# A change to a kernel

A Trainium2 kernel in raw Bass. Each change is traced through the code before it is run; then its result is given, and at the end why.

## The inputs

The reference program's inputs, by name, type and shape:

~~~text
x: float32 [8, 256, 256]
ctx_1024: float32 [8, 120, 256]
mask_1x1xSxS2_ik0: int32 [1, 1, 256, 120]
L0_xattn_w_q: float32 [256, 256]
L0_xattn_w_k: float32 [256, 256]
L0_xattn_w_v: float32 [256, 256]
L0_xattn_w_o: float32 [256, 256]
L0_ffn_gate_w: float32 [256, 64]
L0_ffn_shared_gate_w: float32 [256, 1]
L0_ffn_shared_gate_up_w: float32 [256, 1024]
L0_ffn_shared_down_w: float32 [512, 256]
L0_ffn_expert_gate_up_w: float32 [64, 256, 256]
L0_ffn_expert_down_w: float32 [64, 128, 256]
L1_xattn_W_q: float32 [256, 256]
L1_xattn_b_q: float32 [256]
L1_xattn_W_k: float32 [256, 256]
L1_xattn_b_k: float32 [256]
L1_xattn_W_v: float32 [256, 256]
L1_xattn_b_v: float32 [256]
L1_xattn_W_o: float32 [256, 256]
L1_xattn_b_o: float32 [256]
L1_ffn_gate_weight: float32 [32, 256]
L1_ffn_gate_bias: float32 [32]
L1_ffn_w_gate: float32 [32, 256, 128]
L1_ffn_w_up: float32 [32, 256, 128]
L1_ffn_w_down: float32 [32, 128, 256]
L1_ffn_shared_w_gate: float32 [256, 128]
L1_ffn_shared_w_up: float32 [256, 128]
L1_ffn_shared_w_down: float32 [128, 256]
L1_ffn_anchor_w_gate: float32 [16, 256, 64]
L1_ffn_anchor_w_up: float32 [16, 256, 64]
L1_ffn_anchor_w_down: float32 [16, 64, 256]
~~~

## The kernel

This version passes the check below. Parts that the changes do not touch are left out, as marked.

~~~python
import numpy as np
import concourse.bass as bass
from concourse import mybir
from contextlib import ExitStack
F32 = mybir.dt.float32
I32 = mybir.dt.int32
U32 = mybir.dt.uint32
ALU = mybir.AluOpType
ACT = mybir.ActivationFunctionType
AX = mybir.AxisListType
P = 128
D = 256
NT = 16
NB = 8
SK = 120
H = 16
ROW = 280
E0 = 64
CAP = 128
R1 = 32
NA = 16
E1 = R1 + NA
T1 = 128
TA = 32
K0 = 8
K1 = 7
NEW = 24
BIG = 65536.0
SEG = 17
DUM = R1 * SEG
SEG_A = DUM + 1
DUM_A = SEG_A + NA * SEG
BIG1 = 131072.0
OFF = 30000.0
NEG = -3.0e38
EPS = 1e-5
NTL = T1 + TA
AHEAD, EVERY = 48, 4
NU = 2 * NT
LEAD = 9
NR = 33856
def constants():
    p = np.arange(P, dtype=np.float32)[:, None]
    j = np.arange(P, dtype=np.float32)[None, :]
    t = np.arange(NT, dtype=np.float32)[None, :, None] * P + p[:, :, None]
    k = np.arange(8, dtype=np.float32)[None, None, :]
    parts = [
# ... lines 48 to 67 left out
def tile_order():
    order, anchors = list(range(AHEAD)), list(range(T1, NTL))
    for i in range(AHEAD, T1):
        order.append(i)
        if (i + 1 - AHEAD) % EVERY == 0:
            order.append(anchors.pop(0))
    return order + anchors
ORDER = tile_order()
ROUTED = ORDER.index(T1 - 1) + 1
FIRST_A = ORDER.index(T1)
class Once:
    def __init__(self, engine, sems):
        self.engine, self.sems, self.had = engine, sems, {}
    def wait_ge(self, name, n):
        if n > self.had.get(name, 0):
            self.engine.wait_ge(self.sems[name], n)
            self.had[name] = n
class Chain:
    def __init__(self, sem):
        self.sem, self.n = sem, 0
    def up(self):
        self.n += 1
        return self.sem, 1
WNAMES = ["wq0", "wk0", "wv0", "wo0", "wq1", "wk1", "wv1", "wo1"]
SIGNALS = (
# ... lines 93 to 96 left out
    + [f"yl{i}" for i in range(3)] + [f"w1_{i}" for i in range(8)] + [f"wa_{i}" for i in range(4)]
    + ["pad_s", "pad_a"] + [f"yf{i}" for i in range(4)] + [f"ya{i}" for i in range(4)]
    + ["p_z", "p_va", "p_set", "p_y", "p_xc"]
    + ["s_kt", "s_tr", "s_q", "s_v", "s_s", "s_t", "s_o", "s_wo", "s_h2t", "s_rt", "s_ps"]
# ... lines 101 to 104 left out
    + ["d_sum", "d_ri", "d_as", "d_add", "d_xt", "d_wc", "d_di", "d_ac", "d_va", "d_kt", "d_bq", "d_xc", "d_tot", "d_pad", "d_cnt"]
    + ["d_tab", "d_te", "d_xf", "d_out"]
)
def build(nc, a, out):
    place = constants()[1]
    ncst = sum(n for _, n in place.values())
    buf0 = nc.dram_tensor("buf0", [E0 * P, ROW], F32)
    buf1 = nc.dram_tensor("buf1", [(DUM_A + 1) * P, ROW], F32)
    yb0 = nc.dram_tensor("yb0", [2048 * K0, D], F32)
    yb1 = nc.dram_tensor("yb1", [2048 * 6, D], F32)
    yba = nc.dram_tensor("yba", [2048, D], F32)
    x_d = a["x"].rearrange("b s d -> (b s) d").rearrange("(n p) d -> p n d", p=P)
    out_d = out.rearrange("b s d -> (b s) d").rearrange("(n p) d -> p n d", p=P)
    with ExitStack() as ctx:
        def sb(name, shape, dt=F32):
            return ctx.enter_context(nc.sbuf_tensor(name, shape, dt))
        PS = ctx.enter_context(nc.psum_tensor("PS", [P, 8, 512], F32))
        C = sb("C", [P, ncst])
        def cst(name):
            o, n = place[name]
            return C[:, o:o + n]
        ident, upper, ones = cst("ident"), cst("upper"), cst("ones")
        X = sb("X", [P, NT, D])
        H2T = sb("H2T", [P, 2, NT * P])
        WS1 = sb("WS1", [P, 768])
        BX = sb("BX", [P, 4, ROW])
        XT = sb("XT", [P, 3, 2, P])
        SL = sb("SL", [P, 2, P])
        AC = sb("AC", [P, 3, P])
        AT = sb("AT", [P, 2, P])
        YT = sb("YT", [P, 3, D])
        DF = sb("DF", [P, 4])
        WC = sb("WC", [P, 8])
        DI = sb("DI", [P, NTL], I32)
        TE = sb("TE", [P, NTL])
        TI = sb("TI", [P, NTL], I32)
        JK = sb("JK", [P, 2, 2, 8])
        SS_ = sb("SS_", [P, 2, 512])
        AS_ = sb("AS_", [P, 4, 512])
        BO = sb("BO", [1, D])
        BQK = sb("BQK", [P, 4])
        GB = sb("GB", [P, R1])
        WR1 = sb("WR1", [P, 2, R1])
        SIG = sb("SIG", [P, NT])
        ST = sb("ST", [P, 4, 2, 6])
        MV = sb("MV", [P, 4, 2, 2])
        NW = sb("NW", [P, 4, 2, 2])
        MX = sb("MX", [P, 3, 8])
        BKM = sb("BKM", [P, 2])
        T2_ = sb("T2_", [P, 4, 64])
        KEY = sb("KEY", [P, 4, 64])
        SUM = sb("SUM", [P, 2, 64])
        M8 = sb("M8", [P, 4, 8])
        G8 = sb("G8", [P, 4, 4, 8])
        GS = sb("GS", [P, 4, 16])
        R8 = sb("R8", [P, 4, 2, 8])
        IX = sb("IX", [P, 4, 8], U32)
        AX1 = sb("AX1", [P, 4, 1], U32)
        EW8 = sb("EW8", [P, 4, 8])
        SC1 = sb("SC1", [P, 4, 8])
        RI = sb("RI", [P, 6, 8], I32)
        K8 = sb("K8", [P, 4, 8])
        Z = sb("Z", [P, ROW])
        TU = sb("TU", [P, NTL], I32)
        PAD = sb("PAD", [P, E1], I32)
        TOT = sb("TOT", [P, E1])
        TIL = sb("TIL", [P, E1])
        CUM = sb("CUM", [P, E1])
        CNT = sb("CNT", [P, 8])
        CMP = sb("CMP", [P, E1])
        CNTG = sb("CNTG", [P, 4, 4])
        R = sb("R", [P, NR])
        at = [0]
        def reg(n):
            at[0] += n
            return R[:, at[0] - n:at[0]]
        CT = reg(1920).rearrange("p (c n) -> p c n", c=2)
        for_l0 = at[0]
        CAPM = reg(2 * SK).rearrange("p (n k) -> p n k", n=2)
        MSK = reg(2 * SK).rearrange("p (n k) -> p n k", n=2).bitcast(I32)
        MF = reg(2 * SK).rearrange("p (n k) -> p n k", n=2)
        LG = reg(256).rearrange("p (s e) -> p s e", s=4)
        WR0 = reg(130).rearrange("p (c n) -> p c n", c=2)
        ring = at[0]
        reg(for_l0 + 2048 - ring)
        YLA = reg(4096)
        KALL = reg(3840).rearrange("p (c b e k) -> p c b e k", c=2, b=NB, e=2)
        AW0R = reg(4 * 512)
        AW0 = AW0R.rearrange("p (w c n) -> p w c n", w=4, c=2)
        VAR = reg(NB * 512)
        VA = VAR.rearrange("p (b g e n) -> p b g e n", b=NB, g=8, e=2)
        VAQ = VAR.rearrange("p (b g q d) -> p b g q d", b=NB, g=8, q=4)
        YL = [YLA[:, 0:2048], YLA[:, 2048:4096], AW0R]
        lo = at[0]
        HH = reg(2 * 512).rearrange("p (s n d) -> p s n d", s=2, n=2)
        HT = reg(2 * 512).rearrange("p (s c t) -> p s c t", s=2, c=2)
        QT = reg(2 * 512).rearrange("p (s c t) -> p s c t", s=2, c=2)
        SM = reg(3 * 960).rearrange("p (s h k) -> p s h k", s=3, h=8)
        PT = reg(4 * 512).rearrange("p (s h t) -> p s h t", s=4, h=4)
        CXT = reg(2 * 256).rearrange("p (s c t) -> p s c t", s=2, c=2)
        RCT = reg(2 * 256).rearrange("p (s n) -> p s n", s=2)
        HR = reg(6 * ROW).rearrange("p (s n) -> p s n", s=6)
        BV = reg(D)
        RP = reg(256).rearrange("p (s e) -> p s e", s=4)
        SEL = reg(256).rearrange("p (s e) -> p s e", s=4)
        EQ = reg(12 * R1).rearrange("p (s n) -> p s n", s=2)
        T1_ = reg(256).rearrange("p (s e) -> p s e", s=4)
        SG0R = reg(2048)
        SG0 = SG0R.rearrange("p (c n) -> p c n", c=2)
        AW1 = SG0R.rearrange("p (w c n) -> p w c n", w=4, c=2)
        SD0 = reg(1024).rearrange("p (c n) -> p c n", c=4)
        assert at[0] <= NR
        EWR = [R[:, for_l0 + 2048 + 768 * i:for_l0 + 2816 + 768 * i] for i in range(NEW)]
        W1 = R[:, 0:24576].rearrange("p (e n) -> p e n", e=R1)
        WA = R[:, 24576:28672].rearrange("p (l n) -> p l n", l=NA)
        WD = R[0:64, 28672:32768].rearrange("p (l n) -> p l n", l=NA)
        YF = R[:, 0:NT * 1536].rearrange("p (s n) -> p s n", s=NT)
        YA = R[:, 24576:24576 + NT * D].rearrange("p (s n) -> p s n", s=NT)
        CM3 = SG0R[:, 0:E1 * 16].rearrange("p (e j) -> p e j", j=16)
        PADF = SG0R[:, E1 * 16:E1 * 17]
        sg1 = WS1[:, 0:256].rearrange("p (c n) -> p c n", c=2)
        su1 = WS1[:, 256:512].rearrange("p (c n) -> p c n", c=2)
        sd1 = WS1[:, 512:768]
        yv0 = yb0.rearrange("(t k) d -> t (k d)", k=K0)
        yv1 = yb1.rearrange("(t k) d -> t (k d)", k=6)
        yva = yba.rearrange("(n p) d -> p n d", p=P)
        buf1t = buf1.rearrange("(u p) r -> u p r", p=P)
        S = {name: ctx.enter_context(nc.semaphore(name)) for name in SIGNALS}
        def chunks(name):
            return a[name].rearrange("(c p) n -> p c n", p=P)
        def aw(l, i):
            return (AW1 if l else AW0)[:, i, :, :]
        def ps_scores(u, half):
            return PS[:, (2 * u + half) % 3, :].rearrange("p (h k) -> p h k", k=P)[:, :, 0:SK]
        spot = {}
        def misc(*key):
            return PS[:, spot[key], 0:256]
        def two(ap):
            return ap.rearrange("p (c t) -> p c t", c=2)
        def mm(e, out_, pairs):
            for i, (left, right) in enumerate(pairs):
                m = e.matmul(out_, left, right, start=(i == 0), stop=(i == len(pairs) - 1))
            return m
        def tr2(e, out_, src):
            e.transpose(out_[:, 0:128], src[:, 0:128], ident)
            return e.transpose(out_[:, 128:256], src[:, 128:256], ident)
        def pause(n):
            for _ in range(n):
                yield
        def step(active):
            for g in list(active):
                if next(g, "end") == "end":
                    active.remove(g)
        def width(i):
            return P if ORDER[i] < T1 else 64
        def scattered(w, l, n):
            if l or n >= 0:
                s = n % 6
                w.wait_ge(f"sc{s}", (n // 6 + 1) * 128 if l == 0 else (3 if s < 4 else 2) * 128 + (n // 6 + 1) * 112)
        def waits_x(w, l, n):
            if l == 0:
                w.wait_ge(f"l_x{n // 4}", 16)
            elif n in (0, 2):
                w.wait_ge("d_xc", n // 2 + 1)
            else:
                w.wait_ge("p_xc", 1 if n == 1 else n - 1)
        def sweep(l, main, prepare, finish, first, behind, each=None):
            active = [first] if first is not None else []
            for u in range(-LEAD, NU + 2):
                if u % 4 == (-LEAD) % 4 and (u + LEAD) // 4 < NB:
                    active.append(prepare((u + LEAD) // 4))
                for slot in range(6):
                    main(u, slot)
                    if slot == 4 and u % 2 and 0 <= u - 2 < NU:
                        active.append(finish((u - 2) // 2, active))
                    step(active)
                    if u >= NU - 5 and slot % 2:
                        step(active)
                if each is not None and u > -LEAD + 1:
                    each()
            active.extend(behind)
            while active:
                step(active)
        block = ctx.enter_context(nc.Block())
        @block.tensor
        def _(e):
            w = Once(e, S)
            def attention(l, behind, ready):
                wq, wk, wv, wo = (aw(l, i) for i in range(4))
                turns = [5, 7]
                reader = {}
                def bank(*key, sem, n):
                    b = turns.pop(0)
                    turns.append(b)
                    if b in reader:
                        w.wait_ge(*reader[b])
                    reader[b] = (sem, n)
                    spot[(l,) + key] = b
                    return PS[:, b, 0:256]
# ... lines 304 to 317 left out
                def values_out(b):
                    w.wait_ge(f"l_{WNAMES[4 * l + 2]}", 16)
                    m = bank("v", b, sem="d_v", n=8 * l + b + 1)
                    mm(e, m[0:SK, :], [(CT[:, k, b * SK:b * SK + SK], wv[:, k, :]) for k in range(2)]).then_inc(S["s_v"], 1)
                for b in range(NB):
                    values_out(b)
                def prepare(b):
# ... lines 325 to 427 left out
                def main(u, slot):
                    v, ahead = u - 1, 0 <= u + 1 < NU
                    if slot == 1 and 0 <= u - 2 < NU:
                        values(u - 2)
                    elif slot == 2 and 0 <= v < NU:
                        turn(v, 0)
                    elif slot == 3:
                        if 0 <= v < NU:
                            turn(v, 1)
                        if ahead:
                            scores(u + 1)
                done = set()
                def tables():
                    while NT - 1 not in done:
                        yield
                    yield from pause(4)
                    w.wait_ge("d_sum", 33)
                    m = bank("tot", sem="d_tot", n=1)
                    mm(e, m[:, 0:E1], [(ones, SUM[:, 0, 0:E1])]).then_inc(S["s_tot"], 1)
                    yield from pause(8)
                    w.wait_ge("d_cnt", 4)
                    bank("tab", sem="d_tab", n=1)
                    m = PS[:, spot[1, "tab"], :]
                    for o, col in ((0, 3), (NTL, 2)):
                        e.matmul(m[:, o:o + T1], CNT[:, col:col + 1].broadcast_to([P, P]), ident, start=True, stop=True)
                        x = e.matmul(m[:, o + T1:o + NTL], CNT[:, col + 4:col + 5].broadcast_to([P, P]), ident[:, 0:TA],
                                     start=True, stop=True)
                    x.then_inc(S["s_tab"], 1)
                sweep(l, main, prepare, finish, None, behind + ([tables()] if l else []))
            def shared(l, nchunk, gate, up, down, ready):
                k = 0
                for g in range(4):
                    while any(4 * g + j not in ready for j in range(4)):
                        yield
                    rhs = [H2T[:, c, g * 512:g * 512 + 512] for c in range(2)]
                    w.wait_ge("a_h2t", 16 * l + 4 * g + 4)
                    if l == 0:
                        w.wait_ge("l_s0", 32)
                        w.wait_ge("d_cap", 64)
                        w.wait_ge("a_pt", 64)
                    else:
                        w.wait_ge("l_small", 128)
                        w.wait_ge("a_ex", 128)
                        w.wait_ge("a_pt", 96)
                        w.wait_ge("d_pt", 32)
                    w.wait_ge("d_cx", 16 * l + 16)
                    z0 = k
                    for i in range(nchunk):
                        ws = k % 2
                        if k > 1:
                            w.wait_ge("d_as", 16 * l + k - 1)
                        mm(e, PS[:, 2 * ws, :], [(gate(c, i), rhs[c]) for c in range(2)])
                        mm(e, PS[:, 2 * ws + 1, :], [(up(c, i), rhs[c]) for c in range(2)]).then_inc(S["s_gu"], 1)
                        k += 1
                        yield from pause(6)
                    for j in range(4):
                        n, bk = 4 * g + j, (4, 6)[j % 2]
                        w.wait_ge("d_as", 16 * l + k)
                        if n > 1:
                            w.wait_ge("d_add", 16 * l + n - 1)
                        mm(e, PS[:, bk, 0:256],
                           [(AS_[:, (z0 + i) % 4, j * P:j * P + P], down(i)) for i in range(nchunk)]).then_inc(S["s_dn"], 1)
                        yield from pause(3)
# ... lines 491 to 493 left out
            def turn_rows(i):
                j = i if i < E0 else i - E0
                w.wait_ge(f"bx{j % 4}", 16 * ((0 if i < E0 else 16) + j // 4 + 1))
                if j > 1:
                    w.wait_ge("d_xt", i - 1)
                tr2(e, PS[:, j % 2, 0:256], BX[:, j % 4, 0:D]).then_inc(S["s_ta"], 1)
# ... lines 500 to 531 left out
            regs = {}
            for i in range(NTL + 3):
                if i < NTL:
                    regs[i] = e.value_load(TI[0:1, ORDER[i]:ORDER[i] + 1], min_val=0, max_val=(R1 if ORDER[i] < T1 else NA) - 1)
                    turn_rows(E0 + i)
                if 0 <= i - 1 < NTL:
                    j, wd = i - 1, width(i - 1)
                    w.wait_ge("d_xt", E0 + j + 1)
# ... lines 540 to 551 left out
                    x.then_inc(S["s_g"], 1)
                if 0 <= i - 2 < NTL:
                    j, wd = i - 2, width(i - 2)
                    w.wait_ge("d_ac", E0 + j + 1)
                    if j > 1:
                        w.wait_ge("a_at", j - 1)
                    e.transpose(PS[0:wd, 6 + j % 2, 0:P], AC[:, j % 2, 0:wd], ident).then_inc(S["s_t2"], 1)
                if 0 <= i - 3 < NTL:
                    j, wd = i - 3, width(i - 3)
                    w.wait_ge("a_at", j + 1)
# ... lines 562 to 567 left out
        def _(e):
            w = Once(e, S)
            def w_load(i):
                dst, src, sem = (AW1 if i > 3 else AW0)[:, i % 4, :, :], chunks(WNAMES[i]), S["l_" + WNAMES[i]]
                if i % 4 < 3:
                    e.dma_start(dst, src).then_inc(sem, 16)
                else:
                    e.dma_start(dst[:, 0, :], src[:, 0, :]).then_inc(sem, 16)
                    e.dma_start(dst[0:64, 1, :], src[64:P, 1, :]).then_inc(sem, 16)
                    e.dma_start(dst[64:P, 1, :], src[0:64, 1, :]).then_inc(sem, 16)
            def x_load(i):
                e.dma_start(X[:, 4 * i:4 * i + 4, :], x_d[:, 4 * i:4 * i + 4, :]).then_inc(S[f"l_x{i}"], 16)
# ... lines 580 to 598 left out
            def w1_load(g):
                es = slice(4 * g, 4 * g + 4)
                for k in range(2):
                    for o, nm in enumerate(("w1g", "w1u")):
                        e.dma_start(W1[:, es, k * 256 + o * P:k * 256 + o * P + P],
                                    a[nm][es, k * P:k * P + P, :].rearrange("e p n -> p e n")).then_inc(S[f"w1_{g}"], 16)
                e.dma_start(W1[:, es, 512:768], a["w1d"][es].rearrange("e p n -> p e n")).then_inc(S[f"w1_{g}"], 16)
            def e0_load(i):
                s = i % NEW
                if 5 <= i < NEW:
                    w.wait_ge("s_s", 64)
                    w.wait_ge("s_o", 32)
                    w.wait_ge("s_wo", 16)
                if i >= NEW:
                    w.wait_ge("s_y", i - NEW + 1)
                e.dma_start(EWR[s][:, 0:512].rearrange("p (c n) -> p c n", c=2),
                            a["egu"][i].rearrange("(c p) n -> p c n", p=P)).then_inc(S[f"ew{s // 2}"], 16)
                e.dma_start(EWR[s][:, 512:768], a["ed"][i]).then_inc(S[f"ew{s // 2}"], 16)
            for i in range(NEW):
                e0_load(i)
            def bx0_load(i):
                if i >= 4:
                    w.wait_ge("s_ta", i - 3)
                    w.wait_ge("d_wc", i - 3)
                e.dma_start(BX[:, i % 4, :], buf0[i * P:i * P + P, :]).then_inc(S[f"bx{i % 4}"], 16)
            for i in range(NT - 6, NT):
                scattered(w, 0, i)
            for i in range(4):
                bx0_load(i)
            w.wait_ge("s_dn", 16)
            for i in range(4, 8):
                w_load(i)
            for i in range(E0 + 3):
                if i + 4 < E0:
                    bx0_load(i + 4)
                if 0 <= i - 3 and i - 3 + NEW < E0:
                    e0_load(i - 3 + NEW)
            def yl_loads():
                for s in range(3):
                    w.wait_ge(f"yt{s}", 16 * ((E0 - s + 2) // 3))
                for n in range(3):
                    e.dma_start(YL[n % 3], yv0[n * P:n * P + P, :]).then_inc(S[f"yl{n % 3}"], 16)
                for n in range(NT):
                    if n + 3 < NT:
                        waits_x(w, 1, n)
                        e.dma_start(YL[n % 3], yv0[(n + 3) * P:(n + 4) * P, :]).then_inc(S[f"yl{n % 3}"], 16)
                waits_x(w, 1, 0)
                waits_x(w, 1, 2)
                waits_x(w, 1, NT - 1)
                w.wait_ge("s_v", 16)
                for g in range(2):
                    w1_load(g)
            yl_loads()
            w.wait_ge("s_wo", 32)
            w.wait_ge("s_o", 64)
            w.wait_ge("s_s", 128)
            for g in range(2, 6):
                w1_load(g)
            def pad(x):
                w.wait_ge("d_pad", 1)
                r = e.value_load(PAD[0:1, x:x + 1], min_val=0, max_val=DUM_A * P)
                e.dma_start(buf1[bass.ds(r, P), :], Z[:, :]).then_inc(S["pad_s"], 16)
            for x in range(16):
                pad(x)
            def bx1_load(i):
                w.wait_ge("d_tab", 1)
                r = e.value_load(TU[0:1, ORDER[i]:ORDER[i] + 1], min_val=0, max_val=DUM_A)
                if i == 0:
                    for n in range(NT - 6, NT):
                        scattered(w, 1, n)
                    w.wait_ge("z_dum", 32)
                if i < 16:
                    w.wait_ge("pad_s", 16 * 16)
                elif i == 16:
                    w.wait_ge("pad_s", 16 * 24)
                    w.wait_ge("pad_a", 16 * 8)
                elif i == FIRST_A:
                    w.wait_ge("pad_s", 16 * 40)
                if i >= 4:
                    w.wait_ge("s_ta", E0 + i - 3)
                    w.wait_ge("d_wc", E0 + i - 3)
                else:
                    w.wait_ge("s_ta", E0)
                    w.wait_ge("d_wc", E0)
                e.dma_start(BX[:, i % 4, :], buf1t[bass.ds(r, 1), :, :].rearrange("a p r -> (a p) r")).then_inc(
                    S[f"bx{i % 4}"], 16)
            def yf_load(n):
                if n == 0:
                    w.wait_ge("s_y", E0 + ROUTED)
                    for s in range(3):
                        w.wait_ge(f"yt{s}", 16 * ((E0 + ROUTED - s + 2) // 3))
                e.dma_start(YF[:, n, :], yv1[n * P:n * P + P, :]).then_inc(S[f"yf{n % 4}"], 16)
            for i in range(4):
                bx1_load(i)
            for i in range(NTL + 3):
                if i < 8:
                    pad(16 + 2 * i)
                if i + 4 < NTL:
                    bx1_load(i + 4)
                if 10 <= i < 26:
                    pad(22 + i)
            for n in range(NT):
                if n >= 4:
                    w.wait_ge("d_xf", n - 3)
                yf_load(n)
            w.wait_ge("s_y", E0 + NTL)
            for s in range(3):
                w.wait_ge(f"yt{s}", 16 * ((E0 + NTL - s + 2) // 3))
            for g in range(4):
                e.dma_start(YA[:, 4 * g:4 * g + 4, :], yva[:, 4 * g:4 * g + 4, :]).then_inc(S[f"ya{g}"], 16)
        @block.gpsimd
        def _(e):
            w = Once(e, S)
            e.memset(Z[:, :], 0.0).then_inc(S["p_z"], 1)
            e.memset(VAR, 0.0).then_inc(S["p_va"], 1)
            e.memset(SUM[:, :, :], 0.0).then_inc(S["p_set"], 1)
            e.memset(R8[:, :, :, :], NEG).then_inc(S["p_set"], 1)
            e.memset(GS[:, :, :], NEG).then_inc(S["p_set"], 1)
            def scatter(l, n):
                w.wait_ge("d_ri", 16 * l + n + 1)
                w.wait_ge("a_d", 16 * l + n + 1)
                if l == 0:
                    w.wait_ge("z_b0", 16 * 8)
                for k in range(K1 if l else K0):
                    keep_pace(l)
                    e.indirect_dma_start(
                        out=(buf1 if l else buf0)[:, :], out_offset=bass.IndirectOffsetOnAxis(
                            ap=RI[:, n % 6, k:k + 1].bitcast(U32), axis=0),
                        in_=HR[:, n % 6, :], in_offset=None,
                        bounds_check=((DUM_A + 1) if l else E0) * P - 1, oob_is_err=False).then_inc(S[f"sc{n % 6}"], 16)
                    yield from pause(1 + k % 2)
            at_now = [0, 0]
            def main(u, slot):
                at_now[:] = [u, slot]
            def keep_pace(l):
                u, slot = at_now
                if 0 <= u < NU:
                    if l == 0:
                        w.wait_ge(("d_cap", "d_cap", "d_mx", "d_mx", "a_ex", "a_ex")[slot], 2 * u + (1, 2, 1, 2, 2, 2)[slot])
                    else:
                        w.wait_ge(("d_mx", "a_ex", "d_mx", "a_ex", "a_ex", "a_ex")[slot], 64 + 2 * u + (1, 1, 2, 2, 2, 2)[slot])
            def finish_of(l):
                def finish(n, active):
                    yield from pause(59 if l else 57)
                    yield from scatter(l, n)
                return finish
            def nothing(*_):
                yield
            sweep(0, main, nothing, finish_of(0), None, [])
            def put_back(i, yb, bound):
                w.wait_ge("a_yt", i + 1)
                w.wait_ge("d_di", i + 1)
                j = i if i < E0 else i - E0
                e.indirect_dma_start(
                    out=yb[:, :], out_offset=bass.IndirectOffsetOnAxis(ap=DI[:, j:j + 1].bitcast(U32), axis=0),
                    in_=YT[:, i % 3, :], in_offset=None, bounds_check=bound, oob_is_err=False).then_inc(S[f"yt{i % 3}"], 16)
            w.wait_ge("z_y0", 16 * 16)
            for i in range(E0):
                put_back(i, yb0, 2048 * K0 - 1)
            def y_add():
                for n in range(NT):
                    if n not in (0, 2):
                        yl = YL[n % 3]
                        w.wait_ge(f"yl{n % 3}", 16 * (n // 3 + 1))
                        e.tensor_tensor(yl[:, 0:1024], yl[:, 0:1024], yl[:, 1024:2048], ALU.add).then_inc(*py.up())
                        for wd in (512, 256):
                            w.wait_ge("p_y", py.n)
                            e.tensor_tensor(yl[:, 0:wd], yl[:, 0:wd], yl[:, wd:2 * wd], ALU.add).then_inc(*py.up())
                        w.wait_ge("p_y", py.n)
                        w.wait_ge("d_add", 16)
                        e.tensor_tensor(X[:, n, :], X[:, n, :], yl[:, 0:256], ALU.add).then_inc(S["p_xc"], 1)
                    yield from pause(7)
            py = Chain(S["p_y"])
            sweep(1, main, nothing, finish_of(1), y_add(), [])
            for i in range(NTL):
                yb, bound = (yb1, 2048 * 6 - 1) if ORDER[i] < T1 else (yba, 2047)
                put_back(E0 + i, yb, bound)
        @block.scalar
        def _(e):
# ... lines 778 to 787 left out
            def clear_one():
                if cleared[0] < len(places):
                    flat, r0 = places[cleared[0]]
                    cleared[0] += 1
                    wd = flat.shape[2]
                    e.dma_start(flat[:, r0:r0 + 8, :], Z[:, 0:wd].unsqueeze(1).broadcast_to([P, 8, wd])).then_inc(
                        S["z_b0" if cleared[0] <= 8 else "z_y0"], 16)
# ... lines 795 to 807 left out
                def rstd(s, m, sem):
                    ve, rs = NW[:, s, 0, 0:m], NW[:, s, 1, 0:m]
                    e.activation(ve, ve, ACT.Ln).then_inc(*own.up())
                    w.wait_ge("a_own", own.n)
                    e.activation(rs, ve, ACT.Exp, scale=-0.5).then_inc(S[sem], 1)
# ... lines 813 to 836 left out
                def exps(u, half):
                    z = u % 3
                    src = SM[:, z, 4 * half:4 * half + 4, :] if l == 0 else ps_scores(u, half)
                    w.wait_ge("d_mx", 64 * l + 2 * u + half + 1)
                    if l and u > 2:
                        w.wait_ge("s_t", 64 + 2 * (u - 3) + half + 1)
                    for i in range(4):
                        h = 4 * half + i
                        x = e.activation(SM[:, z, h, :], src[:, i, :], ACT.Exp, bias=MX[:, z, h:h + 1])
                    x.then_inc(S["a_ex"], 1)
                def turned(u, half):
                    r = 2 * (u % 2) + half
                    w.wait_ge("s_t", 64 * l + 2 * u + half + 1)
                    if u > 1:
                        w.wait_ge("s_o", 32 * l + u - 1)
                    e.copy(PT[0:SK, r, :, :], PS[0:SK, 3 + half, :].rearrange("p (h t) -> p h t", h=4)).then_inc(S["a_pt"], 1)
                def rest(n):
                    s = n % 2
                    w.wait_ge("s_o", 32 * l + 2 * n + 2)
                    if n > 1:
                        w.wait_ge("d_cx", 16 * l + n - 1)
                    e.activation(RCT[:, s, :], PS[:, 6, 256:512], ACT.Ln).then_inc(*own.up())
                    w.wait_ge("a_own", own.n)
                    e.activation(RCT[:, s, :], RCT[:, s, :], ACT.Exp, scale=-1.0).then_inc(S["a_rc"], 1)
# ... lines 861 to 905 left out
            def shared(l, nchunk, ready):
                k = 0
                for g in range(4):
                    while any(4 * g + j not in ready for j in range(4)):
                        yield
                    for i in range(nchunk):
                        ws = k % 2
                        yield from pause(3)
                        w.wait_ge("s_gu", (0, 16)[l] + k + 1)
                        if k > 1:
                            w.wait_ge("d_as", (0, 16)[l] + k - 1)
                        e.activation(SS_[:, ws, :], PS[:, 2 * ws, :], ACT.Silu).then_inc(S["a_ss"], 1)
                        k += 1
                        yield from pause(3)
                    yield from pause(12)
# ... lines 921 to 924 left out
            def yt_out(i):
                j = i if i < E0 else i - E0
                w.wait_ge("s_y", i + 1)
                w.wait_ge("d_wc", i + 1)
                if i > 2:
                    w.wait_ge(f"yt{i % 3}", 16 * (i // 3))
                e.activation(YT[:, i % 3, :], PS[:, 4 + j % 2, 0:256], ACT.Copy, scale=WC[:, j % 8:j % 8 + 1]).then_inc(
                    S["a_yt"], 1)
# ... lines 933 to 944 left out
            def pad(x):
                w.wait_ge("d_pad", 1)
                r = e.value_load(PAD[0:1, x:x + 1], min_val=0, max_val=DUM_A * P)
                e.dma_start(buf1[bass.ds(r, P), :], Z[:, :]).then_inc(S["pad_a"], 16)
            def w1_load(g, first):
                es = slice(4 * g + first, 4 * g + first + 2)
                for k in range(2):
                    for o, nm in enumerate(("w1g", "w1u")):
                        e.dma_start(W1[:, es, k * 256 + o * P:k * 256 + o * P + P],
                                    a[nm][es, k * P:k * P + P, :].rearrange("e p n -> p e n")).then_inc(S[f"w1_{g}"], 16)
                e.dma_start(W1[:, es, 512:768], a["w1d"][es].rearrange("e p n -> p e n")).then_inc(S[f"w1_{g}"], 16)
            def wa_load(g):
                ls = slice(4 * g, 4 * g + 4)
                for k in range(2):
                    for o, nm in enumerate(("wag", "wau")):
                        e.dma_start(WA[:, ls, k * P + o * 64:k * P + o * 64 + 64],
                                    a[nm][ls, k * P:k * P + P, :].rearrange("l p n -> p l n")).then_inc(S[f"wa_{g}"], 16)
                e.dma_start(WD[:, ls, :], a["wad"][ls].rearrange("l p n -> p l n")).then_inc(S[f"wa_{g}"], 16)
            w.wait_ge("d_tab", 1)
            w.wait_ge("s_wo", 32)
            w.wait_ge("d_ri", 32)
            for i in range(NTL + 3):
                if i < 16 and i % 2:
                    pad(16 + i)
                if i in (0, 3, 6, 9):
                    w1_load(6 + i // 6, 2 * (i // 3 % 2))
                if i in (18, 22, 26, 30):
                    wa_load((i - 18) // 4)
                if 0 <= i - 1 < NTL:
                    j, wd = i - 1, width(i - 1)
                    w.wait_ge("s_g", E0 + j + 1)
                    if j > 1:
                        w.wait_ge("d_ac", E0 + j - 1)
                    e.activation(SL[:, j % 2, 0:wd], PS[:, 2 + j % 2, 0:wd], ACT.Silu).then_inc(S["a_sl"], 1)
                if 0 <= i - 2 < NTL:
                    j, wd = i - 2, width(i - 2)
                    w.wait_ge("s_t2", j + 1)
                    if j > 1:
                        w.wait_ge("s_y", E0 + j - 1)
                    e.copy(AT[0:wd, j % 2, :], PS[0:wd, 6 + j % 2, 0:P]).then_inc(S["a_at"], 1)
                if 0 <= i - 3 < NTL:
                    yt_out(E0 + i - 3)
            for g in range(4):
# ... lines 988 to 991 left out
        def _(e):
# ... lines 993 to 1002 left out
            def attention(l, route, rows, first, behind, ready, xc):
# ... lines 1004 to 1012 left out
                def values_in(b):
                    m = misc(l, "v", b)[0:SK, :].rearrange("p (g e d) -> p g e d", g=8, e=2)
                    w.wait_ge("s_v", 8 * l + b + 1)
                    if l == 0:
                        w.wait_ge("p_va", 1)
                        e.tensor_copy(VAQ[0:SK, b, :, 0:4:3, :], m).then_inc(S["d_v"], 1)
                    else:
                        w.wait_ge("d_va", 1)
                        e.tensor_tensor(VAQ[0:SK, b, :, 0:4:3, :], m, BV[0:SK, :].rearrange("p (g e d) -> p g e d", g=8, e=2),
                                        ALU.add).then_inc(S["d_v"], 1)
                for b in range(NB):
                    values_in(b)
                def stats(ns, s):
# ... lines 1026 to 1056 left out
                def cap(u, half):
                    n, z = u // 2, u % 3
                    w.wait_ge("s_s", 2 * u + half + 1)
                    if u > 2:
                        w.wait_ge("s_t", 2 * (u - 3) + half + 1)
                    e.scalar_tensor_tensor(
                        out=SM[:, z, 4 * half:4 * half + 4, :], in0=ps_scores(u, half), scalar=-1.0e9,
                        in1=CAPM[:, n % 2, :].unsqueeze(1).broadcast_to([P, 4, SK]),
                        op0=ALU.max, op1=ALU.min).then_inc(S["d_cap"], 1)
                def highest(u, half):
                    z, hs = u % 3, slice(4 * half, 4 * half + 4)
                    if l == 0:
                        w.wait_ge("d_cap", 2 * u + half + 1)
                    else:
                        w.wait_ge("s_s", 64 + 2 * u + half + 1)
                    if u > 2:
                        w.wait_ge("a_ex", 64 * l + 2 * (u - 3) + half + 1)
                    e.tensor_reduce(MX[:, z, hs], ps_scores(u, half) if l else SM[:, z, hs, :], AX.X, ALU.max,
                                    negate=True).then_inc(S["d_mx"], 1)
                def turned(u):
                    w.wait_ge("s_t", 64 + 2 * u + 2)
                    if u > 1:
                        w.wait_ge("s_o", 32 + u - 1)
                    e.tensor_copy(PT[0:SK, 2 * (u % 2) + 1, :, :], PS[0:SK, 4, :].rearrange("p (h t) -> p h t", h=4)).then_inc(
                        S["d_pt"], 1)
                def divide(n):
                    s = n % 2
                    w.wait_ge("a_rc", 16 * l + n + 1)
                    w.wait_ge("s_o", 32 * l + 2 * n + 2)
                    if n > 1:
                        w.wait_ge("s_wo", 16 * l + n - 1)
                    e.tensor_tensor(CXT[:, s, :, :], two(PS[:, 6, 0:256]), two(RCT[:, s, :]), ALU.mult).then_inc(S["d_cx"], 1)
# ... lines 1089 to 1122 left out
            def shared(l, nchunk, ready, add):
                k = 0
                for g in range(4):
                    while any(4 * g + j not in ready for j in range(4)):
                        yield
                    for i in range(nchunk):
                        ws, z = k % 2, k % 4
                        yield from pause(3)
                        w.wait_ge("a_ss", (0, 16)[l] + k + 1)
                        w.wait_ge("s_gu", (0, 16)[l] + k + 1)
                        if nchunk * (g - (2 if nchunk == 1 else 0)) + i >= 4 or l:
                            w.wait_ge("s_dn", max(0, 16 * l + (4 * g if nchunk == 4 else 4 * (g - 3))))
                        e.tensor_tensor(AS_[:, z, :], SS_[:, ws, :], PS[:, 2 * ws + 1, :], ALU.mult).then_inc(S["d_as"], 1)
                        k += 1
                        yield from pause(3)
                    for j in range(4):
                        n = 4 * g + j
                        yield from pause(3)
                        w.wait_ge("s_dn", 16 * l + n + 1)
                        add(n, (4, 6)[j % 2])
# ... lines 1143 to 1178 left out
            def rows0(n):
                s, k = n % 4, n % 2
                PO = misc(0, "ps", n)[:, 0:64]
# ... lines 1182 to 1200 left out
            def add0(n, bank):
                e.scalar_tensor_tensor(out=X[:, n, :], in0=PS[:, bank, 0:256], scalar=SIG[:, n:n + 1], in1=X[:, n, :],
                                       op0=ALU.mult, op1=ALU.add).then_inc(S["d_add"], 1)
# ... lines 1204 to 1207 left out
            def matches(i, scalar):
                j = i if i < E0 else i - E0
                ids, dd, ww = (BX[:, j % 4, o:o + 8] for o in (256, 264, 272))
                e.scalar_tensor_tensor(out=JK[:, j % 2, 0, :], in0=ids, scalar=scalar, in1=dd, op0=ALU.is_equal, op1=ALU.mult,
                                       accum_out=DF[:, j % 4:j % 4 + 1]).then_inc(*dv.up())
                t = dv.n
                if j > 7:
                    w.wait_ge("a_yt", i - 7)
                e.scalar_tensor_tensor(out=JK[:, j % 2, 1, :], in0=ids, scalar=scalar, in1=ww, op0=ALU.is_equal, op1=ALU.mult,
                                       accum_out=WC[:, j % 8:j % 8 + 1]).then_inc(S["d_wc"], 1)
                w.wait_ge("dv", t)
                e.tensor_scalar(DI[:, j:j + 1], DF[:, j % 4:j % 4 + 1], OFF, None, ALU.add).then_inc(S["d_di"], 1)
            def xt_copy(i):
                j = i if i < E0 else i - E0
                w.wait_ge("s_ta", i + 1)
                if j > 2:
                    w.wait_ge("s_g", i - 2)
                e.tensor_copy(XT[:, j % 3, :, :], two(PS[:, j % 2, 0:256])).then_inc(S["d_xt"], 1)
# ... lines 1226 to 1249 left out
            def y_add():
                for n in range(NT):
                    if n in (0, 2):
                        yl = YL[n % 3]
                        w.wait_ge(f"yl{n % 3}", 16 * (n // 3 + 1))
                        e.tensor_tensor(yl[:, 0:1024], yl[:, 0:1024], yl[:, 1024:2048], ALU.add).then_inc(*dv.up())
                        for wd in (512, 256):
                            w.wait_ge("dv", dv.n)
                            e.tensor_tensor(yl[:, 0:wd], yl[:, 0:wd], yl[:, wd:2 * wd], ALU.add).then_inc(*dv.up())
                        w.wait_ge("dv", dv.n)
                        w.wait_ge("d_add", 16)
                        e.tensor_tensor(X[:, n, :], X[:, n, :], yl[:, 0:256], ALU.add).then_inc(S["d_xc"], 1)
                    xc.add(n)
                    yield from pause(7)
# ... lines 1264 to 1376 left out
            def rows1(n):
                s, k = n % 4, n % 2
                PO = misc(1, "ps", n)[:, 0:E1]
                w.wait_ge("s_ps", 16 + n + 1)
                e.tensor_tensor(T2_[:, s, 0:E1], cst("nb1"), PO, ALU.subtract).then_inc(S["d_ps"], 1)
                w.wait_ge("d_sum", 17 + n)
                w.wait_ge("d_sel", 16 + n + 1)
                e.tensor_tensor(SUM[:, 1 - k, 0:E1], SUM[:, k, 0:E1], SEL[:, s, 0:E1], ALU.add).then_inc(S["d_sum"], 1)
                yield
                w.wait_ge("d_ps", 16 + n + 1)
                e.tensor_tensor(KEY[:, s, 0:E1], SEL[:, s, 0:E1], T2_[:, s, 0:E1], ALU.mult).then_inc(*dv.up())
                t = dv.n
                yield
                w.wait_ge("dv", t)
                e.max(K8[:, s, :], KEY[:, s, 0:E1]).then_inc(*dv.up())
                t = dv.n
                yield
                w.wait_ge("dv", t)
                e.tensor_scalar(RI[:, n % 6, :], K8[:, s, :], -1.0, BIG1, ALU.mult, ALU.add).then_inc(S["d_ri"], 1)
                pos_done.add(n)
            def add1(n, bank):
                e.tensor_tensor(X[:, n, :], PS[:, bank, 0:256], X[:, n, :], ALU.add).then_inc(S["d_add"], 1)
            def tables():
                while NT - 1 not in pos_done:
                    yield
                w.wait_ge("s_tot", 1)
                e.tensor_copy(TOT[:, :], misc(1, "tot")[:, 0:E1]).then_inc(S["d_tot"], 1)
                yield
                w.wait_ge("d_tot", 1)
                w.wait_ge("s_wo", 32)
                e.tensor_tensor(PADF[:, :], TOT[:, :], cst("nb1"), ALU.subtract).then_inc(*dv.up())
                yield
                w.wait_ge("dv", dv.n)
                e.tensor_scalar(PAD[:, :], PADF[:, :], BIG1, None, ALU.add).then_inc(S["d_pad"], 1)
                e.tensor_tensor(CM3, TOT[:, :].unsqueeze(2).broadcast_to([P, E1, 16]),
                                cst("step").unsqueeze(1).broadcast_to([P, E1, 16]), ALU.is_gt).then_inc(*dv.up())
                yield
                w.wait_ge("dv", dv.n)
                e.tensor_reduce(TIL[:, :], CM3, AX.X, ALU.add).then_inc(*dv.up())
                yield
                w.wait_ge("dv", dv.n)
                two_ = ((slice(0, R1), R1 - 1, 0, DUM), (slice(R1, E1), NA - 1, SEG_A, DUM_A))
                for es, top, lowest, dummy in two_:
                    e.tensor_tensor_scan(CUM[:, es], ones[:, 0:es.stop - es.start], TIL[:, es], 0.0, ALU.mult, ALU.add).then_inc(
                        *dv.up())
                yield
                w.wait_ge("dv", dv.n)
                w.wait_ge("d_pad", 1)
                part = cst("part")
                for i, (es, top, lowest, dummy) in enumerate(two_):
                    c = CNT[:, 4 * i:4 * i + 4]
                    e.tensor_scalar(CMP[:, es], CUM[:, es], part, 0.0, ALU.is_le, ALU.add, accum_out=c[:, 0:1]).then_inc(*dv.up())
                    e.scalar_tensor_tensor(out=PADF[:, es], in0=CUM[:, es], scalar=part, in1=TIL[:, es], op0=ALU.is_le,
                                           op1=ALU.mult, accum_out=c[:, 1:2]).then_inc(*dv.up())
                    yield
                w.wait_ge("dv", dv.n)
                for i, (es, top, lowest, dummy) in enumerate(two_):
                    c = CNT[:, 4 * i:4 * i + 4]
                    e.tensor_scalar(c[:, 2:3], c[:, 0:1], float(SEG), c[:, 1:2], ALU.mult, ALU.subtract).then_inc(*dv.up())
                    w.wait_ge("dv", dv.n)
                    e.tensor_scalar(c[:, 2:3], c[:, 2:3], part, float(lowest), ALU.add, ALU.add).then_inc(*dv.up())
                    w.wait_ge("dv", dv.n)
                    e.tensor_scalar(c[:, 2:3], c[:, 2:3], float(dummy), None, ALU.min).then_inc(S["d_cnt"], 1)
                    e.tensor_scalar(c[:, 3:4], c[:, 0:1], float(top), None, ALU.min).then_inc(S["d_cnt"], 1)
                    yield
                w.wait_ge("s_tab", 1)
                m = PS[:, spot[1, "tab"], :]
                e.tensor_copy(TI[:, :], m[:, 0:NTL]).then_inc(*dv.up())
                e.tensor_copy(TE[:, 0:T1], m[:, 0:T1]).then_inc(*dv.up())
                e.tensor_scalar(TE[:, T1:NTL], m[:, T1:NTL], float(R1), None, ALU.add).then_inc(*dv.up())
                e.tensor_copy(TU[:, :], m[:, NTL:2 * NTL]).then_inc(S["d_tab"], 1)
            ready1 = set()
            attention(1, route1, rows1, y_add(), [shared(1, 1, ready1, add1), tables()], ready1, xc)
            def yf_add(n):
                yl = YF[:, n, :]
                w.wait_ge(f"yf{n % 4}", 16 * (n // 4 + 1))
                e.tensor_tensor(yl[:, 0:768], yl[:, 0:768], yl[:, 768:1536], ALU.add).then_inc(*dv.up())
                t = dv.n
                w.wait_ge("dv", t)
                w.wait_ge("d_add", 32)
                e.tensor_tensor(X[:, n, :], X[:, n, :], yl[:, 512:768], ALU.add).then_inc(*dv.up())
                e.tensor_tensor(yl[:, 0:256], yl[:, 0:256], yl[:, 256:512], ALU.add).then_inc(*dv.up())
                w.wait_ge("dv", dv.n)
                e.tensor_tensor(X[:, n, :], X[:, n, :], yl[:, 0:256], ALU.add).then_inc(S["d_xf"], 1)
            w.wait_ge("d_tab", 1)
            for i in range(NTL + 3):
                if i < NTL:
                    xt_copy(E0 + i)
                    w.wait_ge(f"bx{i % 4}", 16 * (16 + i // 4 + 1))
                    matches(E0 + i, TE[:, ORDER[i]:ORDER[i] + 1])
                if 0 <= i - 1 < NTL:
                    j, wd = i - 1, width(i - 1)
                    w.wait_ge("a_sl", E0 + j + 1)
                    if j > 1:
                        w.wait_ge("s_t2", j - 1)
                    e.tensor_tensor(AC[:, j % 2, 0:wd], SL[:, j % 2, 0:wd], PS[:, 2 + j % 2, wd:2 * wd], ALU.mult).then_inc(
                        S["d_ac"], 1)
            for n in range(NT):
                yf_add(n)
            for g in range(4):
                ns = slice(4 * g, 4 * g + 4)
                w.wait_ge(f"ya{g}", 16)
                w.wait_ge("d_xf", 4 * g + 4)
                e.tensor_tensor(X[:, ns, :], X[:, ns, :], YA[:, ns, :], ALU.add).then_inc(S["d_out"], 1)
def kernel(**inputs):
    import concourse.bacc as _bacc
    from concourse.bass_utils import run_bass_kernel_spmd as _run
    g = {k: np.asarray(v) for k, v in inputs.items()}
    c = np.ascontiguousarray
    arrays = {
        "x": g["x"],
        "cst": constants()[0],
        "ctxT": c(g["ctx_1024"].reshape(NB * SK, D).T),
        "mask": c(g["mask_1x1xSxS2_ik0"].reshape(256, SK)),
        "wq0": c(g["L0_xattn_w_q"].T), "wk0": c(g["L0_xattn_w_k"].T),
        "wv0": c(g["L0_xattn_w_v"].T), "wo0": c(g["L0_xattn_w_o"].T),
        "wq1": g["L1_xattn_W_q"], "wk1": g["L1_xattn_W_k"],
        "wv1": g["L1_xattn_W_v"], "wo1": g["L1_xattn_W_o"],
        "bqk": np.concatenate([g["L1_xattn_b_q"].reshape(2, P).T, g["L1_xattn_b_k"].reshape(2, P).T], 1),
        "bv": g["L1_xattn_b_v"], "bo": g["L1_xattn_b_o"],
        "gate0": np.concatenate([g["L0_ffn_gate_w"], g["L0_ffn_shared_gate_w"]], 1),
        "sgu0": g["L0_ffn_shared_gate_up_w"], "sd0": g["L0_ffn_shared_down_w"],
        "egu": g["L0_ffn_expert_gate_up_w"], "ed": g["L0_ffn_expert_down_w"],
        "gate1": c(g["L1_ffn_gate_weight"].T), "gbias": g["L1_ffn_gate_bias"],
        "w1g": g["L1_ffn_w_gate"], "w1u": g["L1_ffn_w_up"], "w1d": g["L1_ffn_w_down"],
        "sg1": g["L1_ffn_shared_w_gate"], "su1": g["L1_ffn_shared_w_up"], "sd1": g["L1_ffn_shared_w_down"],
        "wag": g["L1_ffn_anchor_w_gate"], "wau": g["L1_ffn_anchor_w_up"], "wad": g["L1_ffn_anchor_w_down"],
    }
    nc = _bacc.Bacc("TRN2", target_bir_lowering=False, num_devices=1)
    feed, args = {}, {}
    for name, v in arrays.items():
        v = np.ascontiguousarray(v)
        feed["in_" + name] = v
        args[name] = nc.dram_tensor("in_" + name, v.shape, mybir.dt.from_np(v.dtype), kind="ExternalInput").ap()
    out = nc.dram_tensor("out_0", (NB, 256, D), F32, kind="ExternalOutput").ap()
    build(nc, args, out)
    r = _run(nc, [feed], core_ids=[0])
    return r.results[0]["out_0"]
~~~

## The check

Each version is built for the chip and then run in the instruction-level simulator with its race detector on. The run must end, and the outputs must be finite and agree with the reference within bounds. A version can fail by a data race, a semaphore race, a deadlock, NaN or inf, wrong values, a read of memory that it has not written, or a refusal by the build. The simulator fills memory that was never written with NaN and refuses most reads of bytes that still belong to an earlier tile. The race detector takes semaphore waits and drains, with what follows from them, as order. Queue order serves between TensorE's matmuls and transposes, except in the row-tile case below; on another engine it does not order a compute instruction's write after an earlier compute instruction's read, whatever the distance. It also counts as data races, when nothing orders them, two engines on one PSUM bank and 32-partition quadrant, reads included; two matmuls from different row tiles of one tiling mode into one bank and quadrant; and two Pool instructions in which different Q7 cores both read or both write the same 16 partitions, the cores being counted from each operand's start partition. A wait on an engine's compute instruction covers its earlier compute instructions. Most reads of SBUF or PSUM bytes last written under another tensor's name are refused, padding included.

## Change 1, to the kernel above

~~~diff
--- before.py
+++ after.py
@@ -1471,7 +1471,9 @@
                         w.wait_ge("s_t2", j - 1)
                     e.tensor_tensor(AC[:, j % 2, 0:wd], SL[:, j % 2, 0:wd], PS[:, 2 + j % 2, wd:2 * wd], ALU.mult).then_inc(
                         S["d_ac"], 1)
-            for n in range(NT):
+                if ROUTED + 6 <= i:
+                    yf_add(i - ROUTED - 6)
+            for n in range(NTL + 3 - ROUTED - 6, NT):
                 yf_add(n)
             for g in range(4):
                 ns = slice(4 * g, 4 * g + 4)
~~~

### Trace

1. The diff has two hunks in effect, both in the vector block, at and after its layer-1 expert loop.
 - Inside `for i in range(NTL + 3)`, after the `d_ac` product, it adds `if ROUTED + 6 <= i: yf_add(i - ROUTED - 6)`. This touches `YF`, `X`, semaphores `yf0..yf3`, `d_add`, `dv` and `d_xf`.
 - The tail loop becomes `for n in range(NTL + 3 - ROUTED - 6, NT)`, calling the same function on fewer tiles.
 No shape, pool or PSUM bank changes.

2. Constants come first. `tile_order` gives 0..47, then tiles 48..127 with an anchor after every fourth, so anchors follow 51, 55, ..., 127. Before tile 127 stand 127 routed tiles and 19 anchors, so `ORDER.index(127)` is 146 and `ROUTED = 147`. `NTL = 128 + 32 = 160`, and the loop runs i = 0..162.
 The new condition is true from i = 153. It gives n = 0 at 153, n = 5 at 158 and n = 9 at 162. The tail starts at 163 - 147 - 6 = 10 and runs to 15. Each n occurs exactly once and in order, so coverage and the `d_xf` count of 16 are unchanged.

3. What does vector wait for at i = 153? `yf_add(0)` begins with `w.wait_ge(f"yf{n % 4}", 16 * (n // 4 + 1))`, that is `yf0 >= 16`. The printed increment is in `yf_load`: `e.dma_start(YF[:, n, :], ...).then_inc(S[f"yf{n % 4}"], 16)`. That runs on the queue that also holds `bx1_load`.

4. Where does `yf_load(0)` stand on that queue? The code is `for i in range(NTL + 3): ... if i + 4 < NTL: bx1_load(i + 4) ...`, and only after it `for n in range(NT): ... yf_load(n)`. So every `bx1_load` up to tile 159 has to be issued before `yf_load(0)`. The engine executes its own waits in program order, so an unmet wait in `bx1_load` holds the later loads back.

5. Which counts do the last `bx1_load` calls need? For i >= 4 the lines are `w.wait_ge("s_ta", E0 + i - 3)` and `w.wait_ge("d_wc", E0 + i - 3)`.
 - Tile 4 needs `d_wc >= 65`, which is the match of layer-1 tile 0.
 - Tile 100 needs 161, the match of tile 97.
 - Tile 157 needs 218, tile 158 needs 219 and tile 159 needs 220.
 `d_wc` is raised once per `matches`, and layer 0 contributes 64, in line with the `d_wc >= E0` wait for the first four layer-1 loads.

6. What has vector supplied when it reaches the new call? In trip 153 it runs `xt_copy(E0 + 153)` and `matches(E0 + 153, ...)` first, since 153 < 160. That makes `d_wc` 64 + 154 = 218. The product for j = 152 follows, and then `yf_add(0)`.
 The loader can pass tile 157 at 218. At tile 158 it needs 219, which only `matches(E0 + 154)` supplies. That instruction stands in vector trip 154, behind the `yf0` wait.

7. Could the conditions clear some other way? `yf_load(0)` itself asks for `s_y >= E0 + 147` and the `yt` counts. The tensor and gpsimd queues could supply these, since tile 146's down product comes in tensor trip 149. That does not help, because the loader never gets that far.
 The scalar parts printed contain no `yf` load. Its lines 933 to 944 and 988 to 991 are left out, and nothing printed points to a second source. A second source would also upset the existing `16 * (n // 4 + 1)` counts.
 The cycle is therefore closed: vector waits for `yf0`, the loader waits for `d_wc >= 219`, and `d_wc` waits for vector's next trip.

8. Does the offset of 6 help? It gives vector a distance from the last routed tile, but the loader's order is tied to tile 159. It would need `matches` of tile 156 issued first (`d_wc >= 220` strictly needs only tile 155). The first trip at which a `yf_add` could be met is thus 155, and the new call sits at 153, two trips too early. The shortfall holds on every schedule, since all quantities are counts.

9. Remaining places. `YF` for n = 0..9 overlays `W1`, whose readers are the routed expert products. `yf_load(0)` waits for `s_y >= E0 + ROUTED`, so these are finished. The writes `X[:, n, :]` wait for `d_add >= 32`, and operands and engine are the same as in the tail. The `dv` chain is raised only by vector, and each `yf_add` takes its counts from the chain when called. Nothing here fails before the cycle.

10. Weighing. The one fault found is the circular wait between vector trip 153 and the loader's `bx1_load(158)`, certain on every schedule. No data is touched by the moved additions before it, because the `yf0` wait comes first. The forecast is a deadlock.

Verdict before the run: it deadlocks (chance of passing: 3 in 100).

### Result

The version deadlocked.

~~~text
DeadlockException: Deadlock detected!
simulate(): machine quiescent with 6 timeline(s) still parked — deadlock:
  Core 0: DVE waits for SP, SP waits for DVE.
  Core 0: DVE is stuck at I-25148 (TensorTensor, kernel.py:1453): yf0 (Sem164) is 0 and must be >= 16. SP I-13622 (DMACopy, kernel.py:690) would add 16, but comes 10 instructions after I-26400, where SP is stuck; 3 more instructions would add to it.
  Core 0: SP is stuck at I-26400 (FusedRegOps, just before kernel.py:683): d_wc (Sem234) is 218 and must be >= 219. DVE I-25161 (TensorScalarPtr, kernel.py:1216) would add 1, but comes 8 instructions after I-25148, where DVE is stuck; 5 more instructions would add to it.
  Core 0: PE is stuck at I-25979 (FusedRegOps, just before kernel.py:549): d_xt (Sem233) is 218 and must be >= 219. DVE I-25157 (TensorCopy, kernel.py:1225) would add 1, but comes 6 instructions after I-25148, where DVE is stuck; 5 more instructions would add to it.
  Core 0: ACT is stuck at I-19406 (EventSemaphore, just before kernel.py:978): s_g (Sem191) is 218 and must be >= 219. PE I-9810 (Matmult, kernel.py:549) would add 1, but comes 3 instructions after I-25979, where PE is stuck; 5 more instructions would add to it.
  Core 0: PL is stuck at I-15754 (EventSemaphore, just before kernel.py:752): a_yt (Sem213) is 216 and must be >= 217. ACT I-19413 (Activation, kernel.py:931) would add 1, but comes 4 instructions after I-19406, where ACT is stuck; 7 more instructions would add to it.
~~~

## Trying a fix

Steps 6 and 8 found this: the DVE line waits for `yf0` >= 16, the SP line has `d_wc` 218 against 219. `bx1_load(159)` needs 220, supplied by `matches` in vector trip 155. The first `yf_add` must therefore stand at `NTL - 5`, with the tail starting at 8.

~~~diff
--- before.py
+++ after.py
@@ -1472,7 +1472,7 @@
                     e.tensor_tensor(AC[:, j % 2, 0:wd], SL[:, j % 2, 0:wd], PS[:, 2 + j % 2, wd:2 * wd], ALU.mult).then_inc(
                         S["d_ac"], 1)
-                if ROUTED + 6 <= i:
-                    yf_add(i - ROUTED - 6)
-            for n in range(NTL + 3 - ROUTED - 6, NT):
+                if NTL - 5 <= i:
+                    yf_add(i - NTL + 5)
+            for n in range(8, NT):
                 yf_add(n)
             for g in range(4):
~~~

At trip 155 vector has raised `d_wc` to 220 and `d_xt` to 220 before it waits for `yf0`, so the loader passes `bx1_load(159)` and reaches `yf_load(0)`. Its `s_y` and `yt` counts concern tile 146 and need no later vector trip. Trips 155 to 162 take n = 0 to 7, the tail 8 to 15. The left-out tensor and scalar lines are the remaining risk, a small one, because their order among the trips is unchanged. Chance of passing: 92 in 100.

The patched version passed the check.

The run confirms that no deadlock remains with the first `yf_add` at trip 155; the patched version was not run on a chip. The patch cures the fault and gives up two additions in the loop, eight instead of ten. "must therefore stand at `NTL - 5`" is too strong: with the loader's order kept, 155 is the earliest trip, and later ones serve too. That order on SP is another place to mend, not tried here.

## Why change 1 failed

The code decides the case: each queue executes its waits in order, so a wait must not stand in front of an instruction that its own producer's queue still needs before it can raise the awaited count. In the kernel before the change, `yf_add` came after all 163 vector trips, so no match stood behind a `yf` wait.

A chip would be harmed as well (not run): the Trainium skill's page on debugging hangs lists unsatisfiable semaphore waits as a cause.

The trace in hindsight. Steps 4 to 6 decided it: the loader's order, then the count supplied against the count needed. Step 5 has a slip: "Tile 100 needs 161, the match of tile 97". The value 161 is 64 + 97 matches, so the last is tile 96. Step 8 says "It would need `matches` of tile 156 issued first"; tile 155 suffices, as its own parenthesis corrects. Neither touches the cycle, and the patched version, with its first call at step 8's trip 155, passed. Step 7 left open whether unprinted scalar lines load `yf0`. The message settles this: it names an SP DMA as the next to raise it, with 3 more to come, which matches SP's loads 0, 4, 8 and 12.

To carry over. When a consumer is moved into a loop that also feeds its producer's queue, count the last semaphore value the producer's earlier instructions need against what the consumer's queue has supplied at each new wait.
